# A change to a kernel

A Trainium2 kernel in raw Bass. Each change is traced through the code before it is run; then its result is given, and at the end why.

## The inputs

From the reference program:

~~~python
kernel_name = 'mk_gnn_preln_d2_gnn_r64_2a3422'
~~~

The reference program's inputs, by name, type and shape:

~~~text
x: float32 [100000, 128]
src: int32 [50000]
dst: int32 [50000]
edge_weight: float32 [50000]
L0_gnn_Ws: float32 [3, 128, 128]
L0_gnn_att_src: float32 [3, 128]
L0_gnn_att_dst: float32 [3, 128]
L0_gnn_bias: float32 [3, 128]
L1_gnn_We0: float32 [256, 128]
L1_gnn_be0: float32 [128]
L1_gnn_Wn0: float32 [256, 128]
L1_gnn_bn0: float32 [128]
L1_gnn_We1: float32 [384, 128]
L1_gnn_be1: float32 [128]
L1_gnn_Wn1: float32 [256, 128]
L1_gnn_bn1: float32 [128]
L1_gnn_We2: float32 [384, 128]
L1_gnn_be2: float32 [128]
L1_gnn_Wn2: float32 [256, 128]
L1_gnn_bn2: float32 [128]
~~~

## The kernel

This version passes the check below. Parts that the changes do not touch are left out, as marked.

~~~python
import numpy as np
import concourse.bass as bass
from concourse import mybir
from contextlib import ExitStack
N = 100000
E = 50000
C = 128
P = 128
U = 4
GE = -(-E // (P * U))
EP = GE * P * U
NB = GE * U * 2
# ... lines 13 to 27 left out
SG = 7
assert MAPP * MAPN == N and TP * TU == TAIL and BP * BJ == NB and BP <= P and (NM - 1) * P * MU + LP * MU == N and LP <= P and GE % SG == 0
LAYERS = 3
# ... lines 31 to 35 left out
MW = NF
DSTI, OUTL, OUTF, LASTS, FIRSTS, LASTM = range(6)
MAPPED = (LASTS, FIRSTS)
UE = 6
# ... lines 40 to 57 left out
def pipeline(eng, groups, work, un, base=0, last_peeled=0):
# ... lines 59 to 63 left out
    def step(s, i):
        for lag, fn in work:
            g = s - lag
            if i is not None or 0 <= g < groups:
                fn(Turn(i, g + base, un, base))
# ... lines 69 to 75 left out
def after(eng, sem, g, back=1):
    if g.i is not None or g.c >= back:
        eng.wait_ge(sem, g.count(1 - back))
def after_dma(eng, sem, g, each=16, since=0):
    if g.i is not None or g.c - since >= g.un:
        eng.wait_ge(sem, g.uses(0, each, since))
def after_dma_of(eng, sems, g, back, each=16, since=0):
# ... lines 83 to 98 left out
def build(nc, x, edges, edge_w, dst_rows, src_lookups, bnd_rows, bnd_cols, bnd_numbers, slot_numbers, node_numbers,
# ... lines 100 to 103 left out
    V, S, T, Q = nc.vector, nc.scalar, nc.tensor, nc.gpsimd
# ... lines 105 to 125 left out
    with ExitStack() as ctx:
        def sb(name, shape, dt=f32, c=None):
            return (c or ctx).enter_context(nc.sbuf_tensor(name, shape, dt))
        settled = {}
        in_phase = []
        def sem(name):
            in_phase.append(nc.alloc_semaphore(name=name))
            return in_phase[-1]
# ... lines 134 to 138 left out
        def settle(eng):
            if eng.engine not in settled:
                settled[eng.engine] = nc.alloc_semaphore(name=f"settled_{len(settled)}")
            eng.sem_inc(settled[eng.engine], 1)
        def sems(name, n=4):
            return [sem(f"{name}{k}") for k in range(n)]
        banks = [ctx.enter_context(nc.psum_tensor(f"bank{k}", [P, U, P], f32)) for k in range(8)]
        flat_banks = [b[:, :, :].rearrange("p u e -> p (u e)") for b in banks]
        ident = sb("ident", [P, P])
        ones3 = sb("ones3", [3, P], bf16)
        gat_w = sb("gat_w", [C, LAYERS, C])
# ... lines 150 to 156 stand in the diff
        brow3 = [sb(f"brow3_{l}", [3, U, C], bf16) for l in range(LAYERS)]
        brow7 = [sb(f"brow7_{l}", [3 + U, U, C], bf16) for l in range(LAYERS)]
        s_cl = sem("constants_loaded")
        s_el = sem("edges_loaded")
        s_dv = sem("setup_vector_step")
        s_pe = sem("products_ready")
        s_tr = sem("setup_transposed")
        s_mc = sem("map_cleared")
        s_nl = sem("node_numbers_loaded")
        s_st = sem("setup_stored")
        with ExitStack() as c1:
            wT = sb("wT", [C, LAYERS, C], f32, c1)
            att = sb("att", [C, 2 * LAYERS], f32, c1)
# ... lines 170 to 183 left out
            before = sb("before", [GE, 1], f32, c1)
# ... lines 185 to 200 left out
            nothing = sb("nothing", [BP, BJ, C], f32, c1)
# ... lines 202 to 214 left out
            with nc.Block() as block:
                @block.vector
                def _(v):
                    n = [0]
                    def do(ins):
                        n[0] += 1
                        ins.then_inc(s_dv, 1)
                    def seen():
                        v.wait_ge(s_dv, n[0])
# ... lines 224 to 229 stand in the diff
                    do(V.memset(negs[:, :], 0.0))
                    do(V.memset(open_first[:, :], 0.0))
                    do(V.memset(nothing[:, :, :], 0.0))
                    mark["unused"] = n[0]
                    v.wait_ge(s_nl, 16)
                    do(V.tensor_scalar(numbers[:, 0:1], first_numbers[0:MAPP, 0:1], float(MAPN // U),
# ... lines 236 to 321 left out
                    for k in (1, 2):
                        seen()
                        do(V.scalar_tensor_tensor(out=brest[:, :, :], in0=part[k][:, :, :], scalar=ident[0:3, k:k + 1],
                                                  in1=brest[:, :, :], op0=ALU.mult, op1=ALU.add))
                    seen()
                    for l in range(LAYERS):
                        do(V.tensor_copy(brow3[l][:, :, :], brest[:, l:l + 1, :].broadcast_to([3, U, C])))
                        for u in range(U):
                            do(V.tensor_copy(brow7[l][:, u, :], ident[0:3 + U, 3 + u:4 + u].broadcast_to([3 + U, C])))
                        seen()
# ... lines 332 to 338 stand in the diff
                    seen()
# ... lines 340 to 348 stand in the diff
                        last = T.matmul(banks[1][:, l, 1:2], lhsT=wT[:, l, :], rhs=att[:, l:l + 1],
                                        start=True, stop=True)
                    last.then_inc(s_pe, 1)
                    pe.wait_ge(s_el, 16 * len(edge_loads))
                    for of, k in ((slots, 2), (wcol, 3)):
                        for u in range(U):
                            last = T.transpose(banks[k][0:GE, u, :], of[:, u:NT:U], ident[:, :])
# ... lines 356 to 358 left out
                    T.transpose(banks[4][0:1, 1, 0:GE], all_kept[:, U * P - 1:U * P], ident[0:GE, 0:GE]).then_inc(s_tr, 1)
                    pe.wait_ge(s_dv, mark["opened"])
                    T.transpose(banks[5][0:GE, 0, 0:1], open_first[:, 0:GE], ident[0:1, 0:1]).then_inc(s_tr, 1)
# ... lines 362 to 369 left out
                def _(sp):
# ... lines 371 to 396 left out
                    sp.wait_ge(s_st, 16 * (2 * LAYERS + 7))
        end_phase()
        def norm_sems(name):
            return {k: sem(f"{name}_{k}") for k in ("stats", "moments", "var", "root", "rstd", "shift", "done")}
        def norm_tiles(c, tag, n, u):
            return [dict(st=sb(f"{tag}_st{k}", [P, u, 6], f32, c), mv=sb(f"{tag}_mv{k}", [P, u, 2], f32, c),
                         sc=sb(f"{tag}_sc{k}", [P, 4, u], f32, c)) for k in range(n)]
        def norm_vector_a(v, z, t, rows, n, p, u):
# ... lines 405 to 413 left out
            V.tensor_scalar(t["sc"][0:p, 0, 0:u], t["mv"][0:p, 0:u, 1], EPS, None, ALU.add).then_inc(z["var"], 1)
        def norm_scalar_a(a, z, t, n, p, u):
            a.wait_ge(z["var"], n)
            S.activation(t["sc"][0:p, 1, 0:u], t["sc"][0:p, 0, 0:u], ACT.Sqrt).then_inc(z["root"], 1)
        def norm_vector_b(v, z, t, n, p, u):
            v.wait_ge(z["root"], n)
            V.reciprocal(t["sc"][0:p, 2, 0:u], t["sc"][0:p, 1, 0:u]).then_inc(z["rstd"], 1)
            v.wait_ge(z["rstd"], n)
            V.scalar_tensor_tensor(out=t["sc"][0:p, 3, 0:u], in0=t["mv"][0:p, 0:u, 0], scalar=-1.0,
                                   in1=t["sc"][0:p, 2, 0:u], op0=ALU.mult, op1=ALU.mult).then_inc(z["shift"], 1)
# ... lines 424 to 433 left out
        ln1 = {k: sem(f"nodes_norm_{k}") for k in ln_stages}
        ln2 = {k: sem(f"mid_nodes_norm_{k}") for k in ln_stages}
        h_st, g_st, r_st = sems("h_stored", 2), sems("h2_stored", 2), [sems(f"rows_stored{m}_", 2) for m in range(5)]
        d_t0, d_c0, c_t0, c_c0 = (sem(k) for k in ("d_transposed", "d_copied", "c_transposed", "c_copied"))
        d_mm, d_sg, d_ad, d_tr, d_rw = (sems(f"d_{k}", 3) for k in ("product", "gate", "added", "back", "rows"))
        c_mm, c_re, c_tr, c_rw = (sems(f"c_{k}", 3) for k in ("product", "relu", "back", "rows"))
        p_es, p_gx, p_mp, p_rs = (sems(f"p_{k}", UX) for k in ("records", "gathered", "mapped", "rows_stored"))
        p_gi, p_lk, p_ls = (sems(f"p_{k}", UX) for k in ("src_loaded", "looked_up", "lookups_stored"))
        with ExitStack() as c2:
# ... lines 443 to 450 left out
            xT = [ring(f"n_xT{m}_", 4 if 0 < m < 3 else 2) for m in range(4)]
# ... lines 452 to 475 left out
            with nc.Block() as block:
                @block.sync
                def _(sp):
# ... lines 479 to 484 left out
                    def store(to, of, ready, landed, first=0):
                        def fn(g):
                            sp.wait_ge(ready, g.count())
                            settle(sp)
                            sp.dma_start(group_of(macro_rows(to, g, first), g), of[g][0:parts(g), :, :])\
                              .then_inc(landed[g.c % 2], 16)
# ... lines 491 to 498 left out
                    for landed in (h_st, g_st, *r_st):
                        for k in range(2):
                            sp.wait_ge(landed[k], 16 * (GT // 2))
# ... lines 502 to 562 left out
                def _(pe):
                    def enter(bank, of, ready, copied, made):
                        def fn(g):
                            p = parts(g)
                            pe.wait_ge(ready, g.count())
# ... lines 568 to 572 left out
                    def product(m):
# ... lines 574 to 580 left out
                    def back(m):
# ... lines 582 to 613 left out
                def _(a):
                    def root(z, sc):
                        def fn(g):
                            if closes(g):
                                t = of_macro(sc, g)
                                a.wait_ge(z["var"], macro(g).count())
                                S.activation(t[:, 3, :], t[:, 2, :], ACT.Sqrt).then_inc(z["root"], 1)
                        return fn
                    def apply(z, sc, rows, to, landed, entered):
                        def fn(g):
                            p, t = parts(g), of_macro(sc, g)
                            a.wait_ge(z["shift"], macro(g).count())
                            if g.i is not None or g.c >= 2:
                                a.wait_ge(landed[g.c % 2], Turn(g.i, g.c, UN).value(g.c // 2 * 16, UN // 2 * 16))
# ... lines 628 to 635 left out
                    def enter(bank, to, made, copied, used, back):
                        def fn(g):
# ... lines 638 to 640 left out
                            S.activation(to[g][:, :, 0:p], bank[:, :, 0:p], ACT.Copy).then_inc(copied, 1)
                        return fn
                    def gate(m):
# ... lines 644 to 668 left out
                def _(v):
# ... lines 670 to 715 left out
                    def stored(g, landed):
                        if g.i is not None or g.c >= 2:
                            v.wait_ge(landed[g.c % 2], g.value(g.c // 2 * 16, UN // 2 * 16))
# ... lines 719 to 750 left out
        def flat(groups, work):
            for s in range(groups + max(lag for lag, _ in work)):
                for lag, fn in work:
                    if 0 <= s - lag < groups:
                        fn(s - lag)
        def ready(eng, sem, n):
            if n > 0:
                eng.wait_ge(sem, n)
        def of_ring(name, n, shape=(P, U, P), dt=f32, c=None):
            return [sb(f"{name}{k}", list(shape), dt, c) for k in range(n)]
        def group_rows(t, g):
            return t[g * P * U:(g + 1) * P * U, :].rearrange("(p u) c -> p u c", p=P)
        def landed(eng, sem, g, each=16):
            eng.wait_ge(sem[g % len(sem)], (g // len(sem) + 1) * each)
        def left(eng, sem, g, each=16):
            if g >= len(sem):
                landed(eng, sem, g - len(sem), each)
        def all_landed(eng, sem, groups, each=16):
            for g in range(max(0, groups - len(sem)), groups):
                landed(eng, sem, g, each)
        def edges_pass():
            z = norm_sems("edges_norm")
            ld, st, ds_ = sems("edges_loaded", 8), sems("own_rows_stored", 8), sems("dots_stored", 2)
            turned, copied, dotted, out_ready = (sem(f"edges_{k}") for k in ("turned", "copied", "dotted", "dots_copied"))
            with ExitStack() as c2:
# ... lines 776 to 779 left out
                with nc.Block() as block:
                    @block.sync
                    def _(sp):
# ... lines 783 to 788 left out
                        def store_dots(g):
# ... lines 790 to 795 left out
                    def _(v):
# ... lines 797 to 801 left out
                        def copy_dots(g):
                            v.wait_ge(dotted, g + 1)
                            left(v, ds_, g)
                            V.tensor_copy(dt[g % 2][:, :], flat_banks[2 + g % 2][0:2, :]).then_inc(out_ready, 1)
                        flat(GE, [(5, second), (3, first), (9, copy_dots)])
                    @block.scalar
                    def _(a):
# ... lines 809 to 814 left out
                        def copy(g):
                            a.wait_ge(turned, g + 1)
                            ready(a, dotted, g - 1)
                            S.activation(hT[g % 2][:, :], flat_banks[g % 2], ACT.Copy).then_inc(copied, 1)
                        flat(GE, [(4, root), (6, apply), (7, copy)])
                    @block.tensor
                    def _(pe):
                        def turn(g):
# ... lines 823 to 826 left out
                            last.then_inc(turned, 1)
                        def dot(g):
                            pe.wait_ge(copied, g + 1)
                            ready(pe, out_ready, g - 1)
                            T.matmul(flat_banks[2 + g % 2][0:2, :], lhsT=v_own[:, 0, :], rhs=hT[g % 2][:, :],
                                     start=True, stop=True).then_inc(dotted, 1)
                        flat(GE, [(6, turn), (8, dot)])
            end_phase()
        def gat_pass(l):
            last_layer = l == LAYERS - 1
            ends = [(S_ + 1) * SG - 1 for S_ in range(GE // SG)]
            XR, OR = 20, 9
            ix, gx = sems(f"g{l}_indices_loaded", 6), sems(f"g{l}_gathered", XR)
            ol, gl, rl_, xl = (sems(f"g{l}_{k}", n) for k, n in (("own_loaded", OR), ("decay_loaded", 4), ("rows_stored", 4),
                                                               ("raw_loaded", 4)))
            sl, dl = sems(f"g{l}_scalars_loaded", 2), sems(f"g{l}_dots_stored", 2)
            pre_ld, pre_v, pre_p, pre_st, decay_st, far_ld = (sem(f"g{l}_{k}") for k in (
# ... lines 844 to 851 stand in the diff
            with ExitStack() as c2:
                gi = of_ring(f"g{l}_gi", 6, (P, U, MW), i32, c2)
                xs, xo = of_ring(f"g{l}_xs", XR, c=c2), of_ring(f"g{l}_xo", OR, c=c2)
                gb = of_ring(f"g{l}_gb", 4, (P, U * P), c=c2)
                xw, acc = of_ring(f"g{l}_xw", 3, c=c2), of_ring(f"g{l}_acc", 3, (C, U * P), c=c2)
                th, xh, xn = of_ring(f"g{l}_th", 2, c=c2), of_ring(f"g{l}_xh", 3, c=c2), of_ring(f"g{l}_xn", 4, c=c2)
                xr = of_ring(f"g{l}_xr", 4, c=c2) if last_layer else None
# ... lines 859 to 867 stand in the diff
                t0, t1, pr, inv, gm = (of_ring(f"g{l}_{k}", 2, (ST, P), c=c2) for k in ("t0", "t1", "pr", "inv", "gm"))
                mc, lc = sb(f"g{l}_mc", [1, NT + 1], f32, c2), sb(f"g{l}_lc", [1, NT + 1], f32, c2)
                pc = of_ring(f"g{l}_pc", 2, (1, ST), c=c2)
                cols = of_ring(f"g{l}_cols", 2, (P, 2, ST), c=c2)
                zeros = sb(f"g{l}_zeros", [ST, P], f32, c2)
# ... lines 873 to 880 left out
                with nc.Block() as block:
                    @block.vector
                    def _(v):
# ... lines 884 to 916 left out
                        marks["own"] = n_pre[0]
                        def step(ins):
                            n_seg[0] += 1
                            ins.then_inc(vb, 1)
                        def seen():
                            v.wait_ge(vb, n_seg[0])
                        def logits(g):
# ... lines 924 to 932 stand in the diff
                            seen()
                            step(V.tensor_tensor(t1[k][:, :], ee[k][:, 1, :], ee[k][:, 2, :], ALU.max))
                            seen()
                            step(V.tensor_tensor_scan(mx[k][:, 1:P + 1], sc[k][:, 1, :], t1[k][:, :], -FAR, ALU.add, ALU.max))
                            marks["max", s] = n_seg[0]
                        def max_carry(g):
# ... lines 939 to 945 stand in the diff
                            step(V.tensor_tensor_scan(mc[:, s * ST + 1:(s + 1) * ST + 1], tf[:, s * ST:(s + 1) * ST],
                                                      banks[6][0:1, 1, 0:ST], mc[:, s * ST:s * ST + 1], ALU.add, ALU.max))
                            marks["max_carry", s] = n_seg[0]
                        def arguments(g):
# ... lines 950 to 956 stand in the diff
                            step(V.tensor_tensor_scan(mx[k][:, 1:P + 1], sc[k][:, 1, :], t1[k][:, :], mx[k][:, 0:1],
                                                      ALU.add, ALU.max))
                            seen()
                            step(V.tensor_tensor(ee[k][:, 0, :], mx[k][:, 0:P], sc[k][:, 1, :], ALU.add))
                            seen()
                            step(V.tensor_tensor(ev[k][:, :, :], ee[k][:, :, :],
                                                 mx[k][:, 1:P + 1].unsqueeze(1).broadcast_to([ST, 3, P]), ALU.subtract))
                            marks["arguments", s] = n_seg[0]
                        def sums(g):
                            if g not in ends:
                                return
                            s, k = g // SG, g // SG % 2
                            v.wait_ge(ab, s + 1)
                            step(V.tensor_tensor(t0[k][:, :], ex[k][:, 1, :], ex[k][:, 2, :], ALU.add))
                            step(V.tensor_tensor_scan(pr[k][:, :], ex[k][:, 0, :], zeros[:, :], 1.0, ALU.mult, ALU.add))
                            seen()
                            step(V.tensor_tensor_scan(ls[k][:, 1:P + 1], ex[k][:, 0, :], t0[k][:, :], 0.0, ALU.mult, ALU.add))
                            marks["sums", s] = n_seg[0]
                        def sum_carry(g):
# ... lines 976 to 982 stand in the diff
                                                      lc[:, s * ST:s * ST + 1], ALU.mult, ALU.add))
                            marks["sum_carry", s] = n_seg[0]
                        def shares(g):
# ... lines 986 to 992 stand in the diff
                            step(V.tensor_tensor_scan(ls[k][:, 1:P + 1], ex[k][:, 0, :], t0[k][:, :], ls[k][:, 0:1],
                                                      ALU.mult, ALU.add))
                            seen()
                            step(V.reciprocal(inv[k][:, :], ls[k][:, 1:P + 1]))
                            seen()
                            step(V.tensor_tensor(ex[k][:, 1:3, :], ex[k][:, 1:3, :],
                                                 inv[k][:, :].unsqueeze(1).broadcast_to([ST, 2, P]), ALU.mult))
                            marks["shares", s] = n_seg[0]
                            step(V.tensor_tensor(gm[k][:, :], ls[k][:, 0:P], inv[k][:, :], ALU.mult))
                            seen()
                            step(V.tensor_tensor(gm[k][:, :], gm[k][:, :], ex[k][:, 0, :], ALU.mult))
                            marks["decays", s] = n_seg[0]
                        def columns(g):
# ... lines 1006 to 1026 stand in the diff
                            for u in range(U):
                                last = V.scalar_tensor_tensor(out=xw[g % 3][:, u, :], in0=xo[g % OR][:, u, :],
                                                              scalar=column(g, 1, u), in1=xw[g % 3][:, u, :],
                                                              op0=ALU.mult, op1=ALU.add)
                            last.then_inc(selfed, 1)
                        def sum_edges(g):
                            v.wait_ge(turned, g + 1)
# ... lines 1034 to 1036 left out
                            V.tensor_tensor_scan(acc[g % 3][:, :], gb[g % 4][:, :], flat_banks[g % 2],
                                                 acc[(g - 1) % 3][:, U * P - 1:U * P] if g else 0.0, ALU.mult, ALU.add)\
                             .then_inc(summed, 1)
                        def new_rows(g):
                            v.wait_ge(tanh, g + 1)
                            v.wait_ge(half, g + 1)
                            if last_layer:
                                ready(v, final, g - 3)
                            else:
                                left(v, rl_, g)
                                ready(v, back, g - 3)
                            V.scalar_tensor_tensor(out=xn[g % 4][:, :, :], in0=th[g % 2][:, :, :], scalar=0.5,
                                                   in1=xh[g % 3][:, :, :], op0=ALU.mult, op1=ALU.add).then_inc(new, 1)
                        def final_rows(g):
                            v.wait_ge(new, g + 1)
                            landed(v, xl, g)
# ... lines 1053 to 1059 stand in the diff
                    def _(sp):
                        def load_own_scalars(g):
                            if g == 0:
                                for k in range(2):
                                    sp.dma_start(own_s[:, k, :], dots[k:k + 1, :].rearrange("a (g e) -> (a g) e", g=GE))\
                                      .then_inc(pre_ld, 16)
# ... lines 1066 to 1068 left out
                        def store_own_scalars(g):
                            if g == 0:
                                sp.wait_ge(pre_v, marks["own"])
# ... lines 1072 to 1082 left out
                        def load_scalars(g):
# ... lines 1084 to 1088 left out
                            for to, of in ((sc[s % 2][:, 0, :], own_scalars[0]), (ee[s % 2][:, 2, :], own_scalars[1]),
                                           (sc[s % 2][:, 1, :], far_rows)):
                                sp.dma_start(to, of[s * ST:(s + 1) * ST, :]).then_inc(sl[s % 2], 16)
                        def store_decays(g):
# ... lines 1093 to 1095 left out
                            sp.wait_ge(vb, marks["decays", s])
                            sp.dma_start(decays[s * ST:(s + 1) * ST, :], gm[s % 2][:, :]).then_inc(decay_st, 16)
                        def load_decays(g):
                            sp.wait_ge(decay_st, 16 * (g // SG + 1))
                            ready(sp, summed, g - 3)
                            sp.dma_start(gb[g % 4][:, :], decays[g * U:(g + 1) * U, :].rearrange("(a u) e -> a (u e)", a=1)
                                         .broadcast_to([P, U * P])).then_inc(gl[g % 4], 16)
# ... lines 1103 to 1108 left out
                        def store_rows(g):
                            sp.wait_ge(final if last_layer else new, g + 1)
                            to = mid_rows if last_layer else tables[l + 1]
                            sp.dma_start(group_rows(to, g), (xm if last_layer else xn)[g % 4][:, :, :])\
                              .then_inc(rl_[g % 4], 16)
                        def store_dots(g):
                            sp.wait_ge(dots_out, g + 1)
                            sp.dma_start(dots[:, g * P * U:(g + 1) * P * U], dt[g % 2][:, :]).then_inc(dl[g % 2], 16)
                        flat(GE, [(0, load_own_scalars), (0, load_indices), (6, store_own_scalars), (8, load_scalars),
                                  (9, store_decays), (17, load_decays), (15, load_own)]
                             + ([(20, load_raw), (24, store_rows)] if last_layer
                                else [(23, store_rows), (27, store_dots)]))
                        all_landed(sp, rl_, GE)
                        if not last_layer:
                            all_landed(sp, dl, GE)
                    @block.gpsimd
                    def _(q):
                        def gather(g):
                            landed(q, ix, g)
                            ready(q, scaled, g - XR + 1)
                            for u in range(U):
                                q.indirect_dma_start(
                                    out=xs[g % XR][:, u, :], out_offset=None, in_=tables[l],
                                    in_offset=bass.IndirectOffsetOnAxis(
                                        ap=gi[g % 6][:, 0, u:u + 1] if l == 0 else gi[g % 6][:, u, LASTS:LASTS + 1], axis=0)).then_inc(gx[g % XR], 16)
                        flat(GE, [(1, gather)])
                    @block.tensor
                    def _(pe):
                        pe.wait_ge(pre_v, marks["scanned"])
                        T.transpose(banks[6][0:1, 0, 0:GE], own_d[:, 0:1], ident[0:GE, 0:GE])
                        T.transpose(banks[6][0:1, 1, 0:GE], kept_all[:, 0:1], ident[0:GE, 0:GE]).then_inc(pre_p, 1)
# ... lines 1140 to 1153 stand in the diff
                            s, k = g // SG, g // SG % 2
                            pe.wait_ge(vb, marks["max", s])
                            T.transpose(banks[6][0:1, 1, 0:ST], mx[k][:, P:P + 1], ident[0:ST, 0:ST]).then_inc(pb, 1)
                        def max_to_column(g):
                            if g not in ends:
                                return
                            s, k = g // SG, g // SG % 2
                            pe.wait_ge(vb, marks["max_carry", s])
                            T.transpose(banks[6][0:ST, 2, 0:1], mc[:, s * ST:(s + 1) * ST], ident[0:1, 0:1]).then_inc(pb, 1)
                        def sums_to_row(g):
# ... lines 1164 to 1166 left out
                            pe.wait_ge(vb, marks["sums", s])
                            T.transpose(banks[6][0:1, 3, 0:ST], ls[k][:, P:P + 1], ident[0:ST, 0:ST])
                            T.transpose(banks[6][0:1, 3, 64:64 + ST], pr[k][:, P - 1:P], ident[0:ST, 0:ST]).then_inc(pb, 1)
                        def sums_to_column(g):
                            if g not in ends:
                                return
                            s, k = g // SG, g // SG % 2
                            pe.wait_ge(vb, marks["sum_carry", s])
                            T.transpose(banks[6][0:ST, 2, 64:65], lc[:, s * ST:(s + 1) * ST], ident[0:1, 0:1]).then_inc(pb, 1)
                        def to_columns(g):
                            if g not in ends:
                                return
                            s, k = g // SG, g // SG % 2
                            pe.wait_ge(vb, marks["shares", s])
                            if s:
                                pe.wait_ge(vb, marks["columns", s - 1])
                            T.transpose(banks[7][:, 0, 0:ST], ex[k][:, 1, :], ident[0:ST, 0:ST])
                            T.transpose(banks[7][:, 1, 0:ST], ex[k][:, 2, :], ident[0:ST, 0:ST]).then_inc(pb, 1)
                        def turn(g):
                            pe.wait_ge(selfed, g + 1)
                            ready(pe, summed, g - 1)
                            for u in range(U):
                                last = T.transpose(banks[g % 2][:, u, :], xw[g % 3][:, u, :], ident[:, :])
                            last.then_inc(turned, 1)
                        def multiply(g):
                            to = banks[2 + g % 2]
                            pe.wait_ge(summed, g + 1)
                            ready(pe, tanh, g - 1)
                            T.matmul(to[:, :, :], lhsT=ones3[:, :], rhs=brow3[l][:, :, :], start=True, stop=False,
                                     skip_group_check=True)
                            for u in range(U):
                                last = T.matmul(to[:, u, :], lhsT=acc[g % 3][:, u * P:(u + 1) * P], rhs=gat_w[:, l, :],
                                                start=False, stop=True, skip_group_check=True)
                            last.then_inc(product, 1)
# ... lines 1201 to 1206 stand in the diff
                        def dot(g):
                            pe.wait_ge(copied, g + 1)
# ... lines 1209 to 1216 stand in the diff
                        def scale(g):
                            if g % SG == 0:
                                a.wait_ge(vb, marks["columns", g // SG])
                            ready(a, turned, g - 2)
                            for u in range(U):
                                last = S.activation(xw[g % 3][:, u, :], xs[g % XR][:, u, :], ACT.Copy, scale=column(g, 0, u))
                            last.then_inc(scaled, 1)
                        def add_half(g):
                            landed(a, ol, g)
                            ready(a, new, g - 2)
                            S.activation(xh[g % 3][:, :, :], xo[g % OR][:, :, :], ACT.Copy, bias=0.5).then_inc(half, 1)
                        def gate(g):
                            a.wait_ge(product, g + 1)
                            ready(a, new, g - 1)
                            S.activation(th[g % 2][:, :, :], banks[2 + g % 2][:, :, :], ACT.Tanh, scale=0.5).then_inc(tanh, 1)
                        def weights(g):
                            if g not in ends:
                                return
                            s, k = g // SG, g // SG % 2
# ... lines 1236 to 1243 stand in the diff
                            S.activation(nT[g % 2][:, :], flat_banks[4], ACT.Copy).then_inc(copied, 1)
                        def copy_dots(g):
# ... lines 1246 to 1252 stand in the diff
            un = 7
            z = norm_sems("mid_norm")
            masked = sem("mid_norm_masked")
            z_ld, z_st = sems("mid_norm_loaded", un), sems("mid_norm_stored", un)
            with ExitStack() as c2:
                t = norm_tiles(c2, "mid_norm", un, U)
                rows = [sb(f"mid_norm_rows{k}", [P, U, C], f32, c2) for k in range(un)]
                es = [sb(f"mid_norm_es{k}", [P, U, NF], f32, c2) for k in range(un)]
                h = [sb(f"mid_norm_h{k}", [P, U, C], f32, c2) for k in range(un)]
                with nc.Block() as block:
                    @block.sync
                    def _(sp):
# ... lines 1265 to 1270 left out
                        def store(g):
                            sp.wait_ge(z["done"], g.count())
                            settle(sp)
                            sp.dma_start(slot_rows(tables[LAYERS], g), h[g.slot][:, :, :]).then_inc(z_st[g.slot], 16)
# ... lines 1275 to 1286 left out
                            V.tensor_tensor(t[g.slot]["sc"][:, 2:4, :], t[g.slot]["sc"][:, 2:4, :],
                                            es[g.slot][:, :, LASTM].unsqueeze(1).broadcast_to([P, 2, U]), ALU.mult)\
# ... lines 1289 to 1300 left out
        def net_pass(l):
            L = LAYERS + l
            up = l == 1
            last_layer = l == LAYERS - 1
            slot_word = FIRSTS if up else LASTS
            ix, ld, gx, ef, me, oe = (sems(f"n{l}_{k}", UE) for k in (
                "indices_loaded", "loaded", "gathered", "feats_loaded", "mid_loaded", "slots_loaded"))
            fs, rs, sc = (sems(f"n{l}_{k}", UE) for k in ("feats_stored", "rows_stored", "scattered"))
            ones, src_t, src_c, own_t, own_c, edge, relu, norm, msg, total, node, rows = (sem(f"n{l}_{k}") for k in (
                "ones", "src_transposed", "src_copied", "own_transposed", "own_propagated", "edge", "edge_relu", "norm",
                "message", "total", "node", "rows"))
            masked, mid_t, mid_c, gained, added, back = (sem(f"n{l}_{k}") for k in (
# ... lines 1313 to 1325 left out
            with ExitStack() as c2:
                def ring(name, n, shape=(P, U, P), dt=f32):
                    return Ring([sb(f"n{l}_{name}{k}", list(shape), dt, c2) for k in range(n)])
                gi, xs, xd = ring("gi", UE, (P, U, MW), i32), ring("xs", UE), ring("xd", UE)
# ... lines 1330 to 1347 left out
                with nc.Block() as block:
                    @block.sync
                    def _(sp):
# ... lines 1351 to 1356 left out
                        def load(g):
# ... lines 1358 to 1366 left out
                            sp.dma_start(km[g][:, :], keep_rows[:, ds(first_edge(g) + (0 if up else 1), P * U)]
                                         .broadcast_to([P, P * U])).then_inc(ld[b], 16)
# ... lines 1369 to 1390 left out
                        def store_rows(g):
# ... lines 1392 to 1401 left out
                    def _(q):
                        def gather(g):
# ... lines 1404 to 1408 left out
                            for u in range(U):
                                q.indirect_dma_start(
                                    out=xs[g][:, u, :], out_offset=None, in_=tables[L],
                                    in_offset=bass.IndirectOffsetOnAxis(
                                        ap=gi[g][:, u, slot_word:slot_word + 1], axis=0)).then_inc(gx[b], 16)
                        def scatter(g):
# ... lines 1415 to 1418 left out
                            for u in range(U):
                                q.indirect_dma_start(
# ... lines 1421 to 1423 left out
                                    bounds_check=N - 1, oob_is_err=False).then_inc(sc[g.slot], 16)
                        pipeline(q, GE, [(1, gather)] + ([(12, scatter)] if last_layer else []), UE)
                        if last_layer:
                            for k in range(UE):
                                q.wait_ge(sc[k], 16 * U * ((GE - k + UE - 1) // UE))
                    @block.tensor
                    def _(pe):
                        def enter(g):
# ... lines 1432 to 1437 left out
                            pe.wait_ge(gx[b], g.uses(1, 16 * U))
# ... lines 1439 to 1452 left out
                        def weights(g):
# ... lines 1454 to 1456 left out
                        def nodes(g):
# ... lines 1458 to 1460 left out
                            T.matmul(to[:, :, :], lhsT=m7[g][:, :], rhs=brow7[l][:, :, :], start=True, stop=False,
                                     skip_group_check=True)
                            for u in range(U):
                                e = slice(u * P, (u + 1) * P)
                                T.matmul(to[:, u, :], lhsT=dT[g][:, e], rhs=wn[l][:, 0, :], start=False, stop=False,
                                         skip_group_check=True)
                                last = T.matmul(to[:, u, :], lhsT=aT[g][:, e], rhs=wn[l][:, 1, :], start=False, stop=True,
                                                skip_group_check=True)
# ... lines 1469 to 1481 left out
                        def turn_back(g):
# ... lines 1483 to 1486 left out
                            last.then_inc(back, 1)
# ... lines 1488 to 1492 left out
                    def _(a):
                        def copy_src(g):
                            a.wait_ge(src_t, g.count())
                            after(a, edge, g, 3)
                            S.activation(sT[g][:, :], flat_banks[0], ACT.Copy).then_inc(src_c, 1)
                        def relu_edges(g):
# ... lines 1499 to 1502 left out
                            S.activation(eT[g][:, :], flat_of(2, g), ACT.Relu, bias=edge_b[:, l:l + 1]).then_inc(relu, 1)
                        def relu_rows(g):
                            after_dma_of(a, rs, g, 3)
                            a.wait_ge(node, g.count())
                            S.activation(xn[g][:, :, :], bank_of(6, g)[:, :, :], ACT.Relu).then_inc(rows, 1)
# ... lines 1508 to 1513 left out
                        def gain(g):
                            a.wait_ge(node, g.count())
                            after(a, added, g, 3)
                            S.activation(yT[g][:, :], flat_banks[6], ACT.Relu, bias=node_b[:, l:l + 1]).then_inc(gained, 1)
                        def last_rows(g):
                            after_dma_of(a, sc, g, 3, 16 * U)
                            a.wait_ge(back, g.count())
                            S.activation(xn[g][:, :, :], banks[7][:, :, :], ACT.Copy).then_inc(rows, 1)
# ... lines 1522 to 1572 left out
def laid_out(i):
# ... lines 1574 to 1577 left out
    first, last = tiles[:, 0], tiles[:, -1]
    before = np.concatenate([np.full(1, -1, dst.dtype), last[:-1]])
    behind = np.concatenate([first[1:], np.full(1, N, dst.dtype)])
    def columns(a):
# ... lines 1582 to 1593 left out
    arrays = dict(
# ... lines 1595 to 1602 left out
        att=np.concatenate([np.asarray(i["L0_gnn_att_src"]), np.asarray(i["L0_gnn_att_dst"])]).T,
# ... lines 1604 to 1624 left out
~~~

## The check

Each version is built for the chip and then run in the instruction-level simulator with its race detector on. The run must end, and the outputs must be finite and agree with the reference within bounds. A version can fail by a data race, a semaphore race, a deadlock, NaN or inf, wrong values, a read of memory that it has not written, or a refusal by the build. The simulator fills memory that was never written with NaN and refuses most reads of bytes that still belong to an earlier tile.

## Change 1, to the kernel above

~~~diff
--- before.py
+++ after.py
@@ -150,7 +150,7 @@
         gat_b = sb("gat_b", [C, LAYERS])
         edge_b = sb("edge_b", [C, LAYERS])
         node_b = sb("node_b", [C, LAYERS])
-        v_src = sb("v_src", [P, LAYERS, C])
+        v_pad = sb("v_pad", [C, LAYERS, 2 * SG * U - 1])
         v_own = sb("v_own", [C, LAYERS, 2])
         we = [sb(f"we{l}", [C, 2 + (l > 0), C]) for l in range(LAYERS)]
         wn = [sb(f"wn{l}", [C, 2, C]) for l in range(LAYERS)]
@@ -224,6 +224,7 @@
                     do(V.memset(before_i[:, :].bitcast(f32), -1.0))
                     mark["cleared"] = n[0]
                     do(V.memset(ones3[:, :], 1.0))
+                    do(V.memset(v_pad[:, :, :], 0.0))
                     do(V.memset(rec[:, :, LASTM + 1:NF], 0.0))
                     do(V.memset(keep8[:, :], 0.0))
                     do(V.memset(keep_f[:, :], 0.0))
@@ -332,7 +333,7 @@
                         do(V.tensor_copy(brow7[l][0:3, :, :], brest[:, LAYERS + l:LAYERS + l + 1, :]
                                          .broadcast_to([3, U, C])))
                     v.wait_ge(s_pe, 1)
-                    do(V.tensor_copy(v_src[:, :, :], banks[0][:, 0:LAYERS, :]))
+                    do(V.tensor_copy(v_pad[:, :, SG * U - 1:SG * U], banks[1][:, 0:LAYERS, 1:2]))
                     do(V.tensor_copy(v_own[:, :, :], banks[1][:, 0:LAYERS, 0:2]))
                     seen()
                     do(V.tensor_tensor(v_own[:, :, 1], v_own[:, :, 0], v_own[:, :, 1], ALU.add))
@@ -340,9 +341,6 @@
                 @block.tensor
                 def _(pe):
                     pe.wait_ge(s_cl, 16 * len(consts))
-                    for l in range(LAYERS):
-                        T.matmul(banks[0][:, l, :], lhsT=att[:, l:l + 1].broadcast_to([C, P]), rhs=wT[:, l, :],
-                                 start=True, stop=True)
                     for l in range(LAYERS):
                         T.matmul(banks[1][:, l, 0:1], lhsT=wT[:, l, :], rhs=att[:, LAYERS + l:LAYERS + l + 1],
                                  start=True, stop=True)
@@ -844,8 +842,8 @@
                 "own_scalars_loaded", "own_scalar_step", "own_scalars_turned", "own_scalars_stored", "decays_stored",
                 "tile_fars_loaded"))
             vb, pb, ab = (sem(f"g{l}_{k}") for k in ("softmax_step", "softmax_turned", "softmax_weights"))
-            sdot, scaled, selfed, turned, summed, product, tanh, half, new, final, back, copied, dotted, dots_out = (
-                sem(f"g{l}_{k}") for k in ("source_dots", "scaled", "self_added", "turned", "summed", "product", "tanh", "half",
+            raw_t, raw_c, sdot, scaled, selfed, turned, summed, product, tanh, half, new, final, back, copied, dotted, dots_out = (
+                sem(f"g{l}_{k}") for k in ("src_turned", "src_copied", "source_dots", "scaled", "self_added", "turned", "summed", "product", "tanh", "half",
                                            "new_rows", "final_rows", "turned_back", "copied", "dotted", "dots_copied"))
             n_pre, n_seg = [0], [0]
             marks = {}
@@ -859,9 +857,8 @@
                 xm = of_ring(f"g{l}_xm", 4, c=c2) if last_layer else None
                 nT = None if last_layer else of_ring(f"g{l}_nT", 2, (C, U * P), c=c2)
                 dt = None if last_layer else of_ring(f"g{l}_dt", 2, (2, U * P), c=c2)
-                junk = of_ring(f"g{l}_junk", 2, c=c2)
+                xT = of_ring(f"g{l}_xT", 2, (C, U * P), c=c2)
                 ST = SG * U
-                zz = of_ring(f"g{l}_zz", 2, (P, ST), c=c2)
                 sc, ee = of_ring(f"g{l}_sc", 2, (ST, 2, P), c=c2), of_ring(f"g{l}_ee", 2, (ST, 3, P), c=c2)
                 ev, ex = of_ring(f"g{l}_ev", 2, (ST, 3, P), c=c2), of_ring(f"g{l}_ex", 2, (ST, 3, P), c=c2)
                 mx, ls = of_ring(f"g{l}_mx", 2, (ST, P + 1), c=c2), of_ring(f"g{l}_ls", 2, (ST, P + 1), c=c2)
@@ -924,9 +921,9 @@
                             if g not in ends:
                                 return
                             s, k = g // SG, g // SG % 2
-                            v.wait_ge(pb, 6 * s + 1)
+                            v.wait_ge(sdot, SG * (s + 1))
                             landed(v, sl, s, 48)
-                            step(V.tensor_tensor(t0[k][:, :], banks[6][0:ST, 0, :], sc[k][:, 0, :], ALU.add))
+                            step(V.tensor_tensor(t0[k][:, :], banks[7][0:ST, 2 + k, :], sc[k][:, 0, :], ALU.add))
                             seen()
                             step(V.scalar_tensor_tensor(out=ee[k][:, 1, :], in0=t0[k][:, :], scalar=SLOPE, in1=t0[k][:, :],
                                                         op0=ALU.mult, op1=ALU.max))
@@ -939,7 +936,7 @@
                             if g not in ends:
                                 return
                             s = g // SG
-                            v.wait_ge(pb, 6 * s + 2)
+                            v.wait_ge(pb, 5 * s + 1)
                             if s == 0:
                                 pre_seen()
                                 v.wait_ge(far_ld, 16)
@@ -950,7 +947,7 @@
                             if g not in ends:
                                 return
                             s, k = g // SG, g // SG % 2
-                            v.wait_ge(pb, 6 * s + 3)
+                            v.wait_ge(pb, 5 * s + 2)
                             ready(v, ab, s - 1)
                             step(V.tensor_copy(mx[k][:, 0:1], banks[6][0:ST, 2, 0:1]))
                             seen()
@@ -976,7 +973,7 @@
                             if g not in ends:
                                 return
                             s, k = g // SG, g // SG % 2
-                            v.wait_ge(pb, 6 * s + 4)
+                            v.wait_ge(pb, 5 * s + 3)
                             step(V.tensor_copy(pc[k][:, :], banks[6][0:1, 3, 64:64 + ST]))
                             seen()
                             step(V.tensor_tensor_scan(lc[:, s * ST + 1:(s + 1) * ST + 1], pc[k][:, :], banks[6][0:1, 3, 0:ST],
@@ -986,7 +983,7 @@
                             if g not in ends:
                                 return
                             s, k = g // SG, g // SG % 2
-                            v.wait_ge(pb, 6 * s + 5)
+                            v.wait_ge(pb, 5 * s + 4)
                             ready(v, decay_st, 16 * (s - 1))
                             step(V.tensor_copy(ls[k][:, 0:1], banks[6][0:ST, 2, 64:65]))
                             seen()
@@ -1006,21 +1003,11 @@
                             if g not in ends:
                                 return
                             s, k = g // SG, g // SG % 2
-                            v.wait_ge(pb, 6 * s + 6)
+                            v.wait_ge(pb, 5 * s + 5)
                             ready(v, scaled, SG * (s - 1))
                             ready(v, selfed, SG * (s - 1))
                             step(V.tensor_copy(cols[k][:, :, :], banks[7][:, 0:2, 0:ST]))
                             marks["columns", s] = n_seg[0]
-                        def source_dots(g):
-                            landed(v, gx, g, 16 * U)
-                            ready(v, pb, 6 * (g // SG - 2) + 1)
-                            ready(v, sdot, g - 1)
-                            for u in range(U):
-                                i = g % SG * U + u
-                                last = V.tensor_tensor_reduce(out=junk[g % 2][:, u, :], in0=xs[g % XR][:, u, :], in1=v_src[:, l, :],
-                                                              scale=1.0, scalar=0.0, op0=ALU.mult, op1=ALU.add,
-                                                              accum_out=zz[g // SG % 2][:, i:i + 1])
-                            last.then_inc(sdot, 1)
                         def add_self(g):
                             v.wait_ge(scaled, g + 1)
                             landed(v, ol, g)
@@ -1053,7 +1040,7 @@
                             left(v, rl_, g)
                             V.tensor_tensor(xm[g % 4][:, :, :], xn[g % 4][:, :, :], xr[g % 4][:, :, :], ALU.add)\
                              .then_inc(final, 1)
-                        flat(GE, [(6, logits), (7, arguments), (8, sum_carry), (9, columns), (5, source_dots), (17, add_self),
+                        flat(GE, [(6, logits), (7, arguments), (8, sum_carry), (9, columns), (17, add_self),
                                   (6, max_carry), (7, sums), (8, shares), (19, sum_edges), (22, new_rows)]
                              + ([(23, final_rows)] if last_layer else []))
                     @block.sync
@@ -1140,14 +1127,25 @@
                         pe.wait_ge(pre_v, marks["row"])
                         T.transpose(banks[7][0:GE, 0, 0:1], pre_row[:, 2, 1:GE + 1], ident[0:1, 0:1]).then_inc(pre_p, 1)
                         pe.wait_ge(pre_v, marks["own"])
-                        def dots_to_rows(g):
-                            if g not in ends:
-                                return
-                            s = g // SG
-                            pe.wait_ge(sdot, g + 1)
-                            if s:
-                                pe.wait_ge(vb, marks["shares", s - 1])
-                            T.transpose(banks[6][0:ST, 0, :], zz[s % 2][:, :], ident[:, :]).then_inc(pb, 1)
+                        def turn_source(g):
+                            landed(pe, gx, g, 16 * U)
+                            ready(pe, raw_c, g)
+                            if not last_layer:
+                                ready(pe, copied, g - 18)
+                            for u in range(U):
+                                last = T.transpose(banks[4][:, u, :], xs[g % XR][:, u, :], ident[:, :])
+                            last.then_inc(raw_t, 1)
+                        def source_dots(g):
+                            s, k = g // SG, g // SG % 2
+                            pe.wait_ge(raw_c, g + 1)
+                            if g % SG == 0 and s > 1:
+                                pe.wait_ge(vb, marks["max", s - 2])
+                            for u in range(U):
+                                i = g % SG * U + u
+                                last = T.matmul(banks[7][0:ST, 2 + k, :], lhsT=v_pad[:, l, ST - 1 - i:2 * ST - 1 - i],
+                                                rhs=xT[g % 2][:, u * P:(u + 1) * P], start=i == 0, stop=i == ST - 1,
+                                                skip_group_check=True)
+                            last.then_inc(sdot, 1)
                         def max_to_row(g):
                             if g not in ends:
                                 return
@@ -1201,6 +1199,7 @@
                         def turn_back(g):
                             pe.wait_ge(new, g + 1)
                             ready(pe, copied, g)
+                            pe.wait_ge(raw_c, min(g + 19, GE))
                             for u in range(U):
                                 last = T.transpose(banks[4][:, u, :], xn[g % 4][:, u, :], ident[:, :])
                             last.then_inc(back, 1)
@@ -1209,8 +1208,8 @@
                             ready(pe, dots_out, g)
                             T.matmul(flat_banks[5][0:2, :], lhsT=v_own[:, l + 1, :], rhs=nT[g % 2][:, :],
                                      start=True, stop=True).then_inc(dotted, 1)
-                        flat(GE, [(6, max_to_row), (8, sums_to_column), (18, turn), (20, multiply)]
-                             + [(5, dots_to_rows), (6, max_to_column), (7, sums_to_row), (8, to_columns)]
+                        flat(GE, [(6, max_to_row), (8, sums_to_column), (5, turn_source), (18, turn), (20, multiply)]
+                             + [(5, source_dots), (6, max_to_column), (7, sums_to_row), (8, to_columns)]
                              + ([] if last_layer else [(23, turn_back), (25, dot)]))
                     @block.scalar
                     def _(a):
@@ -1236,8 +1235,12 @@
                             a.wait_ge(vb, marks["arguments", s])
                             if s > 1:
                                 a.wait_ge(vb, marks["decays", s - 2])
-                                a.wait_ge(pb, 6 * (s - 1))
+                                a.wait_ge(pb, 5 * (s - 1))
                             S.activation(ex[k][:, :, :], ev[k][:, :, :], ACT.Exp).then_inc(ab, 1)
+                        def copy_source(g):
+                            a.wait_ge(raw_t, g + 1)
+                            ready(a, sdot, g - 1)
+                            S.activation(xT[g % 2][:, :], flat_banks[4], ACT.Copy).then_inc(raw_c, 1)
                         def copy_back(g):
                             a.wait_ge(back, g + 1)
                             ready(a, dotted, g - 1)
@@ -1246,7 +1249,7 @@
                             a.wait_ge(dotted, g + 1)
                             left(a, dl, g)
                             S.activation(dt[g % 2][:, :], flat_banks[5][0:2, :], ACT.Copy).then_inc(dots_out, 1)
-                        flat(GE, [(7, weights), (16, scale), (20, add_half), (21, gate)]
+                        flat(GE, [(5, copy_source), (7, weights), (16, scale), (20, add_half), (21, gate)]
                              + ([] if last_layer else [(24, copy_back), (26, copy_dots)]))
             end_phase()
         def mid_norm_pass():
~~~

### Trace

1. The hunks in order.
- `v_src` [128,3,128] is replaced by `v_pad` [C,3,55] (2·28−1).
- A memset zeroes `v_pad`.
- `v_pad[:, :, 27:28]` is copied from `banks[1][:, 0:3, 1:2]`.
- The three broadcast matmuls into `banks[0]` go.
- Semaphores `raw_t` and `raw_c` are new.
- `junk` and `zz` go, and `xT` (2 × [C,512]) comes.
- `logits` waits on `sdot` and reads `banks[7][0:ST, 2+k, :]`.
- The `pb` counts go from 6 to 5 per segment, and the Vector `source_dots` goes.
- On TensorE, `dots_to_rows` becomes `turn_source` (bank 4) and `source_dots` (bank 7, slots 2 and 3).
- `turn_back` gains a `raw_c` wait.
- ScalarE gains `copy_source` at the head of its work list.

2. Numbers. GE = ceil(50000/512) = 98, SG = 7, ST = 28, with 14 segments and ends 6, 13, ..., 97. Space shrinks: `v_pad` takes 660 bytes against 1536, `xT` equals `junk` at 2 × 2048, and `zz` is gone.

3. Is `v_pad` filled correctly? The product of `wT` with `att[:, l:l+1]` goes to `banks[1][:, l, 1:2]`, and its last matmul increments `s_pe`. Vector waits `s_pe` ≥ 1 before the copy. The memset precedes it by many `seen()` waits, the last being the `seen()` closing the `brow7` loop region or an earlier one, each on the full `s_dv` count. Source [C,3,1] and destination [C,3,1] agree, and Vector may read PSUM. This place is in order.

4. Does the shifted window choose the right row? For i = 0 the slice is 27:55 and column 27 sits at position 0. For i = 13 it is 14:42, position 13. For i = 27 it is 0:28, position 27. So matmul i puts its dot in row i and adds zero to the others. That relies on accumulation over 28 matmuls spread over seven groups.

5. Are the `pb` counts consistent? Per segment the increments left are `max_to_row`, `max_to_column`, `sums_to_row`, `sums_to_column`, `to_columns`, which is five. The waits 5s+1 to 5s+5 match that order, and `weights` waits 5(s−1), which is `to_columns` of s−2. The counts agree.

6. Does anything clear the bits during the accumulation? `to_columns(7s+6)` runs at TensorE step 7s+14. At that step `source_dots` is at g = 7s+9, earlier in the list. So after three groups (i = 0 to 11) of segment s+1, two transposes write `banks[7][:, 0, ...]` and `banks[7][:, 1, ...]`. The Trainium skill's PSUM page says a `first_mm` write clears the bits of the whole bank for the quadrants it writes. The transposes show no flag in print, yet they rewrite the same columns every segment and must overwrite. If they do so by `first_mm`, `source_dots(7s+10)` with `start=False` then overwrites all 28 rows, and rows 0 to 11 become zero. That would give finite wrong logits from segment 1 on, provided the run reaches a comparison.

7. Is bank 7 shared safely between engines? `logits` of segment s reads slot 2+k. The next segment's first matmul, at step 7s+12, comes after `max_to_row(7s+6)`, first in that step, which waits `vb` at the "max" mark. That read is closed. `columns` of segment s reads `banks[7][:, 0:2, 0:ST]` after `pb` 5s+5. TensorE goes on at step 7s+15 with `source_dots(7s+10)`, whose wait is `raw_c` ≥ 7s+11. `turn(7s−3)` in that step needs only columns of s−1, and ScalarE's `scale(7s)`, which waits for columns s, comes at step 7s+16, after `copy_source(7s+10)`. So nothing orders this read against the write in the same bank and quadrant. The bytes are disjoint, so it is a bank conflict that depends on timing: TensorE must first pass four transposes and a ScalarE copy.

8. Does bank 4 turn over without a circle? It is now shared by `turn_source`/`copy_source` and `turn_back`/`copy_back` for l = 0 and 1. The lines are:
`ready(pe, copied, g - 18)` in `turn_source`, lag 5;
`a.wait_ge(raw_t, g + 1)` in `copy_source`, lag 5;
`a.wait_ge(back, g + 1)` in `copy_back`, lag 24;
`pe.wait_ge(raw_c, min(g + 19, GE))` in `turn_back`, lag 23.

9. First trips, g = 0 to 18 (steps 5 to 23). `ready` waits only for n > 0, and g−18 ≤ 0, so `copied` is not waited for. `turn_source(g)` needs `raw_c` ≥ g, from `copy_source(g−1)` a step earlier. At step 23 TensorE issues `turn_source(18)`, then `turn_back(0)`, which waits `raw_c` ≥ 19, given by ScalarE's `copy_source(18)` at its step 23. These trips close.

10. Step 24, g = 19, on both queues. TensorE reaches `turn_source(19)` with `ready(pe, copied, 1)`. It needs one increment of `copied`, and the only printed one is in `copy_back`; the first comes from `copy_back(0)`. ScalarE runs `copy_back(0)` at step 0 + 24 = 24. Its list is `[(5, copy_source), (7, weights), (16, scale), (20, add_half), (21, gate)]` followed by `[(24, copy_back), (26, copy_dots)]`, and `flat` calls a step's functions in list order. So in step 24 ScalarE issues `copy_source(19)` first, which waits `raw_t` ≥ 20. That twentieth increment is the end of `turn_source(19)`.

11. Could either queue slip past? The waits stand in each engine's own instruction stream, so `copy_back(0)` cannot issue while `copy_source(19)` waits. `turn_source(19)` stands before the `turn_back` of its step on TensorE, and its transposes follow its own wait. `turn_back(0)` has already been issued at step 23, so `back` is 1, but nobody reaches its reader. ScalarE waits for `raw_t` 20, TensorE for `copied` 1, and each increment lies behind the other's wait. No other engine raises either semaphore in the printed lines. The circle is closed in layer 0 whatever the timing.

12. The rest, briefly. `xT` is reused with `ready(a, sdot, g - 1)`, which is `source_dots(g−2)` done, so its two slots suffice. In `gather`, reuse of `xs` waits `scaled` of g−20; `scale` waits columns, which follow `sdot` for that segment, so TensorE's reads of `xs` are finished. The last layer skips the `copied` wait and has no `turn_back`, but the run does not get there.

13. Weighing. The mutual wait at step 24 of layer 0 is certain on every schedule and stops the run before any output is compared, so the probable loss of partial sums in bank 7 would not be the first thing seen. The unordered bank 7 access can arise from step 15 on and would be met earlier, but it touches disjoint bytes and depends on timing. The forecast is that the version hangs with TensorE waiting on `copied` and ScalarE on `raw_t`.

Verdict before the run: it deadlocks (chance of passing: 3 in 100).

### Result

The version failed with a data race.

~~~text
PsumBankConflict: PSUM bank conflict (core 0): PE WRITE(bank7) and the earlier DVE READ(bank7) both use PSUM bank 7, partitions 0-31, and nothing orders them: the earlier instruction is DVE instruction #5427 and engine PE is only synchronized with DVE instructions through #5424.
Prior Instruction I-20406 : DVE TensorCopy wait:S[g0_softmax_turned]>=5 out=[dt.float32@g0_cols0_set:[[56, 128], [1, 56]]] in=[dt.float32@bank7_set:[[512, 128], [128, 2], [1, 28]]]  update:S[g0_softmax_step]++1
Current Instruction I-25204 :  PE Matmult wait:S[g0_src_copied]>=11 out=[dt.float32@bank7_set+384:[[512, 28], [1, 128]]] in=[dt.float32@g0_xT0_set:[[512, 128], [1, 128]], dt.float32@v_pad_set+15:[[165, 128], [1, 28]]] start_tensor_calc=False stop_tensor_calc=False tile_size=(128, 32) tile_position=(0, 0) 
~~~

## Trying a fix

Step 7 found this conflict. The DVE `TensorCopy`, #5427, is `columns` of segment 0; the PE `Matmult` with `g0_src_copied` >= 11 and `v_pad` offset 15 = 27 - 12 is `source_dots(10)`, `i` = 12. PE knows DVE only through #5424. Steps 6 and 10 need mending too.

~~~diff
--- before.py
+++ after.py
@@ -1007,5 +1007,5 @@
                             ready(v, scaled, SG * (s - 1))
                             ready(v, selfed, SG * (s - 1))
-                            step(V.tensor_copy(cols[k][:, :, :], banks[7][:, 0:2, 0:ST]))
+                            step(V.tensor_copy(cols[k][:, :, :], banks[6][:, 0:2, 0:ST]))
                             marks["columns", s] = n_seg[0]
                         def add_self(g):
@@ -1179,6 +1179,6 @@
                             if s:
                                 pe.wait_ge(vb, marks["columns", s - 1])
-                            T.transpose(banks[7][:, 0, 0:ST], ex[k][:, 1, :], ident[0:ST, 0:ST])
-                            T.transpose(banks[7][:, 1, 0:ST], ex[k][:, 2, :], ident[0:ST, 0:ST]).then_inc(pb, 1)
+                            T.transpose(banks[6][:, 0, 0:ST], ex[k][:, 1, :], ident[0:ST, 0:ST])
+                            T.transpose(banks[6][:, 1, 0:ST], ex[k][:, 2, :], ident[0:ST, 0:ST]).then_inc(pb, 1)
                         def turn(g):
                             pe.wait_ge(selfed, g + 1)
@@ -1250,6 +1250,7 @@
                             left(a, dl, g)
                             S.activation(dt[g % 2][:, :], flat_banks[5][0:2, :], ACT.Copy).then_inc(dots_out, 1)
-                        flat(GE, [(5, copy_source), (7, weights), (16, scale), (20, add_half), (21, gate)]
-                             + ([] if last_layer else [(24, copy_back), (26, copy_dots)]))
+                        flat(GE, ([] if last_layer else [(24, copy_back)])
+                             + [(5, copy_source), (7, weights), (16, scale), (20, add_half), (21, gate)]
+                             + ([] if last_layer else [(26, copy_dots)]))
             end_phase()
         def mid_norm_pass():
~~~

Bank 7 now holds only the dots during the segments, so no transpose can clear their bits. In bank 6, `to_columns` follows `shares`, and the next `max_to_row` waits for a later `vb` count than `columns`. `copy_back` first in ScalarE's step supplies `copied` before `copy_source` waits for `raw_t`; `back` comes from the step before. No count or space changes. The risk is a left-out line, or accumulation behaving otherwise than expected. Chance of passing: 86 in 100.

The patched version passed the check.

The run confirms that the three hunks together remove the conflict and that no hang or wrong value remains in the simulator; the patched version was not run on a chip. The bank move cures the fault. Neither the `copy_back` hunk nor the loss of sums from step 6 was tested alone. In layers 0 and 1, from step 24 on, `copy_source` now issues behind `copy_back`. The shifted dots stay.

## Why change 1 failed

The rule comes from the message and the Trainium skill's PSUM page: a TensorE write and a VectorE read in one bank and quadrant need an order, even on different bytes.

Before the change only `to_columns` wrote bank 7 in the loop, guarded by `marks["columns", s - 1]`.

A chip would be harmed where the two overlap: the page reports `PSUM_COLLISION` and wrong read data.

The trace in hindsight. Step 13 went wrong. Step 7 found the exact pair and said that "nothing orders" them. Step 13 then set it below the deadlock because it "touches disjoint bytes and depends on timing". Whether the two overlap on a chip does depend on timing, but the check objects to missing order, not to an observed overlap. No wait joins the two, so the order is missing on every schedule. Step 7's own numbers put it at step 15 for segment 0, against step 24 for the circle, so it was met first.

The circle of steps 10 and 11 holds by the printed waits, but the failing run stopped before it. The patched version does not have it: `(24, copy_back)` at the head of the list puts `copy_back(0)` ahead of `copy_source(19)` on ScalarE.

Step 6's cleared bits were not reached by a comparison either. The patched version keeps the `to_columns` transposes out of bank 7, so they no longer touch the bank where the dots accumulate.

To carry over. When a change adds an access to a PSUM bank that another engine also reads or writes, check that waits, direct or by way of other instructions, order the two wherever they share a bank and quadrant. Rank an unordered pair by the step at which it is reached, not by how likely an overlap in time seems.
